# A change to a kernel

A Trainium2 kernel in Tile for eight cores. Each change is traced through the code before it is run; then its result is given, and at the end why.

## The inputs

From the reference program:

~~~python
kernel_name = 'mk_xattn_ffn_d2_seqx_r8_44d623'
~~~

The reference program's inputs, by name, type and shape, before any split over the cores:

~~~text
x: bfloat16 [32, 128, 128]
ctx_1024: bfloat16 [32, 120, 128]
L0_xattn_fm_w: bfloat16 [8, 8]
L0_xattn_fm_b: bfloat16 [8]
L0_xattn_fc_w: bfloat16 [128, 256]
L0_xattn_fc_b: bfloat16 [128]
L0_ffn_w_red: bfloat16 [128, 16]
L0_ffn_wg: bfloat16 [8, 16]
L0_ffn_w1: bfloat16 [8, 128, 512]
L0_ffn_b1: bfloat16 [8, 512]
L0_ffn_w2: bfloat16 [8, 512, 128]
L0_ffn_b2: bfloat16 [8, 128]
L1_xattn_ln_g: bfloat16 [128]
L1_xattn_ln_b: bfloat16 [128]
L1_xattn_cln_g: bfloat16 [128]
L1_xattn_cln_b: bfloat16 [128]
L1_xattn_Wq: bfloat16 [128, 1024]
L1_xattn_Wkv: bfloat16 [128, 128]
L1_xattn_Wo: bfloat16 [1024, 128]
L1_xattn_Wff1: bfloat16 [128, 1024]
L1_xattn_Wff2: bfloat16 [512, 128]
L1_ffn_router_w: bfloat16 [8, 128]
L1_ffn_w1: bfloat16 [8, 128, 512]
L1_ffn_w2: bfloat16 [8, 512, 128]
~~~

## The kernel

This version passes the check below. Lines that stand in the diff are not repeated here, as marked.

~~~python
# ... lines 1 to 6 stand in the diff
AX = mybir.AxisListType
PSUM = bass.MemoryType.PSUM
EPS = 1e-5
# ... lines 10 to 16 stand in the diff
def bc(ap, axis, shape):
    return ap.unsqueeze(axis).broadcast_to(shape)
def kernel(tc, ins, outs):
    from contextlib import ExitStack
    nc = tc.nc
    v, sc, pe, gp, sy = nc.vector, nc.scalar, nc.tensor, nc.gpsimd, nc.sync
    out = outs[0]
    with ExitStack() as es:
        W = es.enter_context(tc.tile_pool(name="w", bufs=1))
        A = es.enter_context(tc.tile_pool(name="act", bufs=1))
        R = es.enter_context(tc.tile_pool(name="rot", bufs=2))
        S = es.enter_context(tc.tile_pool(name="small", bufs=4))
        PB = es.enter_context(tc.tile_pool(name="pb", bufs=2, space=PSUM))
        PM = es.enter_context(tc.tile_pool(name="pm", bufs=4, space=PSUM))
        def pbig():
            return PB.tile([128, 1024], F32, name="big")
        def pmid(dt=F32):
            return PM.tile([128, 512 if dt == F32 else 1024], dt, name="mid")
        x_sb = A.tile([128, NB, D], BF, name="x_sb")
        c_sb = A.tile([K, NB, D], BF, name="c_sb")
        fmw = W.tile([8, 8], BF, name="fmw")
        fmb = W.tile([1, 8], BF, name="fmb")
        fcw = W.tile([128, 256], BF, name="fcw")
        fcb = W.tile([128, 128], BF, name="fcb")
# ... lines 41 to 47 stand in the diff
        wq = W.tile([128, 1024], BF, name="wq")
        wkv = W.tile([128, 128], BF, name="wkv")
        wo = W.tile([128, 8, 128], BF, name="wo")
        wff1 = W.tile([128, 1024], BF, name="wff1")
        wff2 = W.tile([128, 4, 128], BF, name="wff2")
# ... lines 53 to 93 stand in the diff
            mv = S.tile([P, n, 2], F32, name=nm + "mv")
            for i in range(n):
                v.bn_stats(out=st[:, i, :], in_=src[:, i, :])
            for i in range(n):
                v.bn_aggr(out=mv[:, i, :], in_=st[:, i, :])
            va = S.tile([P, n], F32, name=nm + "va")
            if kind == 1:
                v.tensor_scalar(out=va[:], in0=mv[:, :, 1], scalar1=EPS, scalar2=None, op0=ALU.add)
            else:
                v.tensor_scalar(out=va[:], in0=mv[:, :, 1], scalar1=1.0 + EPS, scalar2=EPS * EPS, op0=ALU.mult, op1=ALU.add)
            rstd = S.tile([P, n], F32, name=nm + "rs")
            gp.tensor_tensor(out=rstd[:], in0=va[:], in1=nhalf[0:P, 0:n], op=ALU.pow)
# ... lines 106 to 112 stand in the diff
        pe.matmul(pw[:, 0:8], lhsT=fmwr[:].rearrange("p h e -> p (h e)"), rhs=idb[0:8, 0:8], start=True, stop=True)
        wpm = W.tile([128, 2, 8], F32, name="wpm")
# ... lines 115 to 121 stand in the diff
            v.tensor_tensor(out=bdq[:, :, i].rearrange("p h s e -> p h (s e)"), in0=wb, in1=mb, op=ALU.mult)
            gp.tensor_tensor(out=bdqf[:, :, i].rearrange("p h s e -> p h (s e)"), in0=wb, in1=mb, op=ALU.mult)
        bdq_g = bdq[:].rearrange("p (g j) i s e -> p g (j i s e)", g=4)
        bdqf_g = bdqf[:].rearrange("p (g j) i s e -> p g (j i s e)", g=4)
        brow = W.tile([1, 8, 2, 8], BF, name="brow")
        v.tensor_copy(out=brow[:, :, 0], in_=bc(fmb[:], 1, [1, 8, 8]))
        v.tensor_scalar(out=brow[:, :, 1], in0=bc(fmb[:], 1, [1, 8, 8]), scalar1=-1.0, scalar2=None, op0=ALU.mult)
        pbi = pmid()
        pe.matmul(pbi[:, 0:1], lhsT=brow[:].rearrange("p a s e -> p (a s e)"), rhs=ones[:, 0:1], start=True, stop=True)
        bcol = W.tile([128, 1], F32, name="bcol")
# ... lines 132 to 184 stand in the diff
        for i in range(2):
# ... lines 186 to 196 stand in the diff
                ps4 = ps[:].rearrange("p (j g k) -> p j g k", j=2, g=4)
# ... lines 198 to 212 stand in the diff
                pe.transpose(pot[:, c * 128 : (c + 1) * 128], of[:, c * 128 : (c + 1) * 128], idb[:])
            oT = R.tile([128, 2, 128], BF, name="oT0")
            v.tensor_copy(out=oT[:].rearrange("p c q -> p (c q)"), in_=pot[:, 0:256])
# ... lines 216 to 229 stand in the diff
        wgn2 = W.tile([8, 1], F32, name="wgn2")
        v.tensor_tensor(out=wgs[:], in0=wgf[:], in1=wgf[:], op=ALU.mult)
        v.tensor_reduce(out=wgn2[:], in_=wgs[:], axis=AX.X, op=ALU.add)
        wgn = W.tile([8, 1], F32, name="wgn")
        v.tensor_scalar(out=wgn2[:], in0=wgn2[:], scalar1=1e-8, scalar2=None, op0=ALU.max)
        gp.tensor_tensor(out=wgn[:], in0=wgn2[:], in1=nhalf[0:8, 0:1], op=ALU.pow)
        v.tensor_scalar(out=wgs[:], in0=wgf[:], scalar1=wgn[:], scalar2=None, op0=ALU.mult)
        pg = pmid()
        pe.transpose(pg[0:16, 0:8], wgs[:], idf[0:8, 0:8])
        wgT = W.tile([16, 8], F32, name="wgT")
        v.tensor_copy(out=wgT[:], in_=pg[0:16, 0:8])
        pr = pmid(BF)
        pe.transpose(pr[0:16, 0:128], wred[:], idb[:])
        wredT = W.tile([16, 128], F32, name="wredT")
        v.tensor_copy(out=wredT[:], in_=pr[0:16, 0:128])
        pgm = pmid()
# ... lines 246 to 256 stand in the diff
        rwT = W.tile([128, 8], F32, name="rwT")
        v.tensor_copy(out=rwT[:], in_=prr[:, 0:8])
        vecf = W.tile([128, 4], F32, name="vecf")
        v.tensor_copy(out=vecf[:], in_=prr[:, 8:12])
        mvc, rsc = ln_stats(c_sb[:], NB, 1, "c1")
        cn = A.tile([K, NB, D], BF, name="cn")
        for b in range(NB):
            ln_apply(cn[:, b], c_sb[:, b], mvc, rsc, b)
        pcn = pmid(BF)
        for b in range(NB):
            pe.transpose(pcn[:, b * K : (b + 1) * K], cn[:, b, :], idb[0:K, 0:K])
# ... lines 268 to 274 stand in the diff
        gp.memset(KBD[:], 0.0)
        for s in range(2):
            v.tensor_copy(out=KBD[64 * s : 64 * s + 64, :, s, :], in_=pk1[64 * s : 64 * s + 64, 0:480].rearrange("p (b k) -> p b k", b=NB))
        VT = A.tile([K, NB, 65], BF, name="VT")
        gp.memset(VT[:, :, 64:65], 1.0)
        pv1 = pmid()
# ... lines 281 to 446 stand in the diff
            with tc.collective(replica_groups=[list(range(8))], shared_outs=[every[:]], sems=1) as cc:
                (recv,) = cc.sems
                cc.remote_dma_broadcast_einops(every[:], ob[:], remote_sem=recv, repeat="R p f -> S p R f")
# ... lines 450 to 452 stand in the diff
~~~

## The check

Each version is built for the chip and then run in the instruction-level simulator with its race detector on. The run must end, and the outputs must be finite and agree with the reference within bounds. A version can fail by a data race, a semaphore race, a deadlock, NaN or inf, wrong values, a read of memory that it has not written, or a refusal by the build. The simulator fills memory that was never written with NaN and refuses most reads of bytes that still belong to an earlier tile. Tile gives a tile its slot at its first write; tiles of one tag take their slots in the order in which the code first writes them, while other ready work may be reordered; a deadlock over slots is found when the kernel is built.

## Change 1, to the kernel above

~~~diff
--- before.py
+++ after.py
@@ -1,6 +1,8 @@
 import concourse.bass as bass
 from concourse import mybir
 F32 = mybir.dt.float32
+F32R = mybir.dt.float32r
+I32 = mybir.dt.int32
 BF = mybir.dt.bfloat16
 ALU = mybir.AluOpType
 AF = mybir.ActivationFunctionType
@@ -10,7 +12,7 @@
 NB, Q, K, D, H = 4, 128, 120, 128, 16
 SC0 = 1.0 / (128.0 ** 0.5)
 OFF0 = 60.0
-OFF1 = -10.0
+LIM = 1e30
 def input_shard_spec():
     s = (("core_a", "core_b", "hbm"), None, None)
     return {"x": s, "ctx_1024": s}
@@ -41,7 +43,8 @@
         wred = W.tile([128, 16], BF, name="wred")
         wg = W.tile([8, 16], BF, name="wg")
         w1 = W.tile([128, 8, 512], BF, name="w1")
-        b1r = W.tile([8, 512], BF, name="b1r")
+        w127 = W.tile([128, 8, 512], BF, name="w127")
+        w1p = W.tile([128, 8, 512], BF, name="w1p")
         w2 = W.tile([128, 8, 4, 128], BF, name="w2")
         b2 = W.tile([8, 128], BF, name="b2")
         vecr = W.tile([4, 128], BF, name="vecr")
@@ -53,41 +56,48 @@
         rw = W.tile([8, 128], BF, name="rw")
         m1 = W.tile([128, 8, 512], BF, name="m1")
         m2 = W.tile([128, 8, 4, 128], BF, name="m2")
+        idf = W.tile([128, 128], F32, name="idf")
+        gp.memset(idf[:], 0.0)
+        gp.affine_select(out=idf[:], in_=idf[:], pattern=[[-1, 128]], compare_op=ALU.not_equal, fill=1.0, base=0, channel_multiplier=1)
+        m16 = W.tile([128, 16], F32, name="m16")
+        gp.memset(m16[:], 1.0)
+        gp.affine_select(out=m16[:], in_=m16[:], pattern=[[-8, 16]], compare_op=ALU.is_ge, fill=0.0, base=0, channel_multiplier=1)
+        gp.affine_select(out=m16[:], in_=m16[:], pattern=[[8, 16]], compare_op=ALU.is_ge, fill=0.0, base=7, channel_multiplier=-1)
+        sy.dma_start(out=fmw[:], in_=ins["L0_xattn_fm_w"][:, :])
         sc.dma_start(out=c_sb[:], in_=ins["ctx_1024"].rearrange("b k d -> k b d"))
         sy.dma_start(out=x_sb[:], in_=ins["x"].rearrange("b q d -> q b d"))
-        gp.dma_start(out=fmw[:], in_=ins["L0_xattn_fm_w"][:, :])
-        sy.dma_start(out=fmb[:], in_=ins["L0_xattn_fm_b"][:].unsqueeze(0))
-        sc.dma_start(out=fcw[:], in_=ins["L0_xattn_fc_w"][:, :])
+        sc.dma_start(out=fmb[:], in_=ins["L0_xattn_fm_b"][:].unsqueeze(0))
+        sy.dma_start(out=fcw[:], in_=ins["L0_xattn_fc_w"][:, :])
         sy.dma_start(out=fcb[:], in_=ins["L0_xattn_fc_b"][:].partition_broadcast(128))
         sy.dma_start(out=wred[:], in_=ins["L0_ffn_w_red"][:, :])
         sy.dma_start(out=wg[:], in_=ins["L0_ffn_wg"][:, :])
         for i, n in enumerate(["ln_g", "ln_b", "cln_g", "cln_b"]):
             gp.dma_start(out=vecr[i : i + 1, :], in_=ins["L1_xattn_" + n][:].unsqueeze(0))
+        sy.dma_start(out=wkv[:], in_=ins["L1_xattn_Wkv"][:, :])
         sy.dma_start(out=w1[:], in_=ins["L0_ffn_w1"].rearrange("e d f -> d e f"))
-        sy.dma_start(out=b1r[:], in_=ins["L0_ffn_b1"][:, :])
+        sy.dma_start(out=w127[:], in_=ins["L0_ffn_w1"][:, 127, :].partition_broadcast(128))
+        sy.dma_start(out=w1p[127:128], in_=ins["L0_ffn_b1"][:, :].unsqueeze(0))
         sy.dma_start(out=w2[:], in_=ins["L0_ffn_w2"].rearrange("e (p c) d -> p e c d", c=4))
         sy.dma_start(out=b2[:], in_=ins["L0_ffn_b2"][:, :])
-        sy.dma_start(out=wkv[:], in_=ins["L1_xattn_Wkv"][:, :])
+        sy.dma_start(out=rw[:], in_=ins["L1_ffn_router_w"][:, :])
         sy.dma_start(out=wq[:], in_=ins["L1_xattn_Wq"][:, :])
         sy.dma_start(out=wff1[:], in_=ins["L1_xattn_Wff1"][:, :])
         sy.dma_start(out=wff2[:], in_=ins["L1_xattn_Wff2"].rearrange("(p c) d -> p c d", c=4))
         sy.dma_start(out=wo[:], in_=ins["L1_xattn_Wo"].rearrange("(c p) d -> p c d", p=128))
-        sy.dma_start(out=rw[:], in_=ins["L1_ffn_router_w"][:, :])
         sy.dma_start(out=m1[:], in_=ins["L1_ffn_w1"].rearrange("e d f -> d e f"))
         sy.dma_start(out=m2[:], in_=ins["L1_ffn_w2"].rearrange("e (p c) d -> p e c d", c=4))
-        idf = W.tile([128, 128], F32, name="idf")
-        gp.memset(idf[:], 0.0)
-        gp.affine_select(out=idf[:], in_=idf[:], pattern=[[-1, 128]], compare_op=ALU.not_equal, fill=1.0, base=0, channel_multiplier=1)
         idb = W.tile([128, 128], BF, name="idb")
         v.tensor_copy(out=idb[:], in_=idf[:])
         ones = W.tile([1, 128], BF, name="ones")
         v.memset(ones[:], 1.0)
-        m16 = W.tile([128, 16], F32, name="m16")
-        gp.memset(m16[:], 1.0)
-        gp.affine_select(out=m16[:], in_=m16[:], pattern=[[-8, 16]], compare_op=ALU.is_ge, fill=0.0, base=0, channel_multiplier=1)
-        gp.affine_select(out=m16[:], in_=m16[:], pattern=[[8, 16]], compare_op=ALU.is_ge, fill=0.0, base=7, channel_multiplier=-1)
+        onec = W.tile([128, 1], F32, name="onec")
+        v.memset(onec[:], 1.0)
         nhalf = W.tile([128, 4], F32, name="nhalf")
         v.memset(nhalf[:], -0.5)
+        off0 = W.tile([128, 1], F32, name="off0")
+        v.memset(off0[:], OFF0)
+        negm = W.tile([128, 1], F32, name="negm")
+        v.tensor_reduce(out=negm[:], in_=idf[:].rearrange("p (j r) -> p j r", j=4)[:, :, 16:32], axis=AX.XY, op=ALU.add, negate=True)
         def ln_stats(src, n, kind, nm):
             P = src.shape[0]
             st = S.tile([P, n, 6], F32, name=nm + "st")
@@ -106,7 +116,6 @@
             return mv, rstd
         def ln_apply(dst, src, mv, rstd, i):
             v.tensor_scalar(out=dst, in0=src, scalar1=mv[:, i, 0:1], scalar2=rstd[:, i : i + 1], op0=ALU.subtract, op1=ALU.mult)
-        mv0, rs0 = ln_stats(x_sb[:], NB, 1, "x0")
         fmwr = W.tile([8, 16, 8], BF, name="fmwr")
         v.tensor_copy(out=fmwr[:], in_=bc(fmw[:], 1, [8, 16, 8]))
         pw = pmid()
@@ -115,7 +124,7 @@
         v.tensor_copy(out=wpm[:, 0], in_=pw[:, 0:8])
         v.tensor_scalar(out=wpm[:, 1], in0=pw[:, 0:8], scalar1=-1.0, scalar2=None, op0=ALU.mult)
         bdq = W.tile([128, 16, 2, 2, 8], BF, name="bdq")
-        bdqf = W.tile([128, 16, 2, 2, 8], F32, name="bdqf")
+        bdqf = W.tile([128, 16, 2, 2, 8], F32R, name="bdqf")
         mb = bc(m16[:], 2, [128, 16, 16])
         wb = bc(wpm[:].rearrange("p s e -> p (s e)"), 1, [128, 16, 16])
         for i in range(2):
@@ -132,53 +141,57 @@
         v.tensor_copy(out=bcol[:], in_=pbi[:, 0:1])
         bvrow = W.tile([1, 16, 8], BF, name="bvrow")
         v.tensor_copy(out=bvrow[:], in_=bc(fmb[:], 1, [1, 16, 8]))
-        negm = W.tile([128, 1], F32, name="negm")
-        v.tensor_reduce(out=negm[:], in_=idf[:].rearrange("p (j r) -> p j r", j=4)[:, :, 16:32], axis=AX.XY, op=ALU.add, negate=True)
         cT = A.tile([128, NB, K], BF, name="cT")
         pct = pmid(BF)
         for b in range(NB):
             pe.transpose(pct[:, b * K : (b + 1) * K], c_sb[:, b, :], idb[0:K, 0:K])
         v.tensor_copy(out=cT[:], in_=pct[:, 0 : NB * K].rearrange("p (b k) -> p b k", b=NB))
-        QT = []
-        for hf in range(2):
-            xnT = R.tile([128, 2 * Q], F32, name="xn0T")
+        mv0, rs0 = ln_stats(x_sb[:], NB, 1, "x0")
+        KT = [A.tile([128, 4, 2, K], BF, name="KT%d" % h) for h in range(2)]
+        QT = [A.tile([128, 4, 2 * Q], BF, name="QT%d" % h) for h in range(2)]
+        VF = A.tile([K, NB, H, 17], BF, name="VF")
+        gp.memset(VF[:, :, :, 16:17], 1.0)
+        def kfeat(h):
+            rh = cT[:, 2 * h : 2 * h + 2].rearrange("p b k -> p (b k)")
+            for gq in range(2):
+                pk = pmid()
+                for gg in range(2):
+                    pe.matmul(pk[:, gg * 240 : (gg + 1) * 240], lhsT=bdq_g[:, gq * 2 + gg], rhs=rh, start=True, stop=True)
+                kf = R.tile([128, 4, K], F32, name="kf")
+                sc.activation(out=kf[:].rearrange("p b k -> p (b k)"), in_=pk[:, 0:480], func=AF.Exp, bias=bcol[:])
+                km = S.tile([128, 4], F32, name="km")
+                v.tensor_reduce(out=km[:], in_=kf[:], axis=AX.X, op=ALU.max)
+                kd = R.tile([128, 4, K], F32, name="kd")
+                gp.tensor_tensor(out=kd[:], in0=kf[:], in1=bc(km[:], 2, [128, 4, K]), op=ALU.subtract)
+                kh = R.tile([128, 4, K], BF, name="kh")
+                sc.copy(out=kh[:], in_=kd[:])
+                v.scalar_tensor_tensor(out=KT[h][:, 2 * gq : 2 * gq + 2].rearrange("p g b k -> p (g b k)"), in0=kh[:].rearrange("p b k -> p (b k)"), scalar=negm[:], in1=kd[:].rearrange("p b k -> p (b k)"), op0=ALU.mult, op1=ALU.add)
+        def qfeat(h):
+            xnT = R.tile([128, 2 * Q], F32R, name="xn0T")
             px = pmid()
             for i in range(2):
-                b = 2 * hf + i
+                b = 2 * h + i
                 xn = R.tile([128, D], F32, name="xn0")
                 ln_apply(xn[:], x_sb[:, b], mv0, rs0, b)
                 pe.transpose(px[:, i * 128 : (i + 1) * 128], xn[:], idf[:])
             v.tensor_copy(out=xnT[:], in_=px[:, 0:256])
-            qt = A.tile([128, 4, 2 * Q], BF, name="QT%d" % hf)
-            for gp2 in range(2):
+            for gq in range(2):
                 pq = pmid()
                 for gg in range(2):
-                    pe.matmul(pq[:, gg * 256 : (gg + 1) * 256], lhsT=bdqf_g[:, gp2 * 2 + gg], rhs=xnT[:], start=True, stop=True)
-                sc.activation(out=qt[:, gp2 * 2 : gp2 * 2 + 2].rearrange("p g q -> p (g q)"), in_=pq[:], func=AF.Exp, bias=bcol[:])
-            QT.append(qt)
-        KT = A.tile([128, 4, NB, K], BF, name="KT")
-        for g in range(4):
-            pk = pmid()
-            pe.matmul(pk[:, 0:480], lhsT=bdq_g[:, g], rhs=cT[:].rearrange("p b k -> p (b k)"), start=True, stop=True)
-            kf = R.tile([128, NB, K], F32, name="kf")
-            sc.activation(out=kf[:].rearrange("p b k -> p (b k)"), in_=pk[:, 0:480], func=AF.Exp, bias=bcol[:])
-            km = S.tile([128, NB], F32, name="km")
-            v.tensor_reduce(out=km[:], in_=kf[:], axis=AX.X, op=ALU.max)
-            kd = R.tile([128, NB, K], F32, name="kd")
-            gp.tensor_tensor(out=kd[:], in0=kf[:], in1=bc(km[:], 2, [128, NB, K]), op=ALU.subtract)
-            kh = R.tile([128, NB, K], BF, name="kh")
-            v.tensor_copy(out=kh[:], in_=kd[:])
-            v.scalar_tensor_tensor(out=KT[:, g].rearrange("p b k -> p (b k)"), in0=kh[:].rearrange("p b k -> p (b k)"), scalar=negm[:], in1=kd[:].rearrange("p b k -> p (b k)"), op0=ALU.mult, op1=ALU.add)
-        VF = A.tile([K, NB, H, 17], BF, name="VF")
-        gp.memset(VF[:, :, :, 16:17], 1.0)
-        pv = pmid()
-        for b in range(NB):
-            pe.matmul(pv[0:K, b * 128 : (b + 1) * 128], lhsT=cT[:, b], rhs=bdq[:, :, 0, 0, :], start=True, stop=False)
-            pe.matmul(pv[0:K, b * 128 : (b + 1) * 128], lhsT=ones[:, 0:K], rhs=bvrow[:].rearrange("p h e -> p (h e)"), start=False, stop=True)
-        pvv = pv[0:K, :].rearrange("p (b h e) -> p (b h) e", b=NB, h=H)
-        VFf = VF[:].rearrange("p b h e -> p (b h) e")
-        sc.activation(out=VFf[:, :, 0:8], in_=pvv, func=AF.Exp)
-        sc.activation(out=VFf[:, :, 8:16], in_=pvv, func=AF.Exp, scale=-1.0)
+                    pe.matmul(pq[:, gg * 256 : (gg + 1) * 256], lhsT=bdqf_g[:, gq * 2 + gg], rhs=xnT[:], start=True, stop=True)
+                sc.activation(out=QT[h][:, gq * 2 : gq * 2 + 2].rearrange("p g q -> p (g q)"), in_=pq[:], func=AF.Exp, bias=bcol[:])
+        def vfeat():
+            pv = pmid()
+            for b in range(NB):
+                pe.matmul(pv[0:K, b * 128 : (b + 1) * 128], lhsT=cT[:, b], rhs=bdq[:, :, 0, 0, :], start=True, stop=False)
+                pe.matmul(pv[0:K, b * 128 : (b + 1) * 128], lhsT=ones[:, 0:K], rhs=bvrow[:].rearrange("p h e -> p (h e)"), start=False, stop=True)
+            pvv = pv[0:K, :].rearrange("p (b h e) -> p (b h) e", b=NB, h=H)
+            VFf = VF[:].rearrange("p b h e -> p (b h) e")
+            sc.activation(out=VFf[:, :, 0:8], in_=pvv, func=AF.Exp)
+            sc.activation(out=VFf[:, :, 8:16], in_=pvv, func=AF.Exp, scale=-1.0)
+        kfeat(0)
+        qfeat(0)
+        vfeat()
         xb = A.tile([128, NB, D], F32, name="xb")
         gp.tensor_tensor(out=xb[:], in0=x_sb[:], in1=bc(fcb[:], 1, [128, NB, D]), op=ALU.add)
         pf = pmid(BF)
@@ -186,11 +199,23 @@
             pe.transpose(pf[:, i * 128 : (i + 1) * 128], fcw[:, i * 128 : (i + 1) * 128], idb[:])
         fcT = W.tile([128, 2, 128], BF, name="fcT")
         v.tensor_copy(out=fcT[:], in_=pf[:, 0:256].rearrange("p (c d) -> p c d", c=2))
-        RC0 = A.tile([128, NB, 16], F32, name="RC0")
-        RC1 = A.tile([128, NB, 16], F32, name="RC1")
-        def attn0(b, x1t, i):
-            qt = QT[b // 2]
-            qs = (b % 2) * Q
+        RC = A.tile([128, 2, NB, 16], F32, name="RC")
+        X1 = [A.tile([128, 2, D], F32, name="X1_%d" % h) for h in range(2)]
+        def attn0(b, slow=None):
+            h, i = b // 2, b % 2
+            qt, kt = QT[h], KT[h]
+            qs = i * Q
+            if slow:
+                mx = S.tile([128, 2, 2, 4], BF, name="smx")
+                for jp in range(2):
+                    ps = pbig()
+                    ps4 = ps[:].rearrange("p (j g k) -> p j g k", j=2, g=4)
+                    for g in range(4):
+                        for jj in range(2):
+                            j = jp * 2 + jj
+                            pe.matmul(ps4[:, jj, g, 0:K], lhsT=qt[32 * j : 32 * j + 32, g, qs : qs + Q], rhs=kt[32 * j : 32 * j + 32, g, i, :], start=True, stop=True)
+                    v.tensor_reduce(out=mx[:, jp], in_=ps4[:, :, :, 0:K], axis=AX.X, op=ALU.max, negate=True)
+                nmt = slow_nmt(mx[:].rearrange("p a j g -> p (a j g)"), slow)
             ET = R.tile([K, 4, 4, Q], BF, name="ET")
             for jp in range(2):
                 ps = pbig()
@@ -198,15 +223,20 @@
                 for g in range(4):
                     for jj in range(2):
                         j = jp * 2 + jj
-                        pe.matmul(ps4[0:K, jj, g, :], lhsT=KT[32 * j : 32 * j + 32, g, b, :], rhs=qt[32 * j : 32 * j + 32, g, qs : qs + Q], start=True, stop=True)
-                sc.activation(out=ET[:, 2 * jp : 2 * jp + 2], in_=ps4[0:K], func=AF.Exp, scale=SC0, bias=off0[0:K])
+                        pe.matmul(ps4[0:K, jj, g, :], lhsT=kt[32 * j : 32 * j + 32, g, i, :], rhs=qt[32 * j : 32 * j + 32, g, qs : qs + Q], start=True, stop=not slow)
+                        if slow:
+                            pe.matmul(ps4[0:K, jj, g, :], lhsT=slow["sel"][:, j * 4 + g], rhs=nmt[:], start=False, stop=True)
+                if slow:
+                    sc.activation(out=ET[:, 2 * jp : 2 * jp + 2], in_=ps4[0:K], func=AF.Exp, scale=SC0)
+                else:
+                    sc.activation(out=ET[:, 2 * jp : 2 * jp + 2], in_=ps4[0:K], func=AF.Exp, scale=SC0, bias=off0[0:K])
             po = pmid()
             po3 = po[:, 0 : 16 * 17].rearrange("p (h e) -> p h e", h=16)
-            for h in range(16):
-                pe.matmul(po3[:, h, :], lhsT=ET[:, h % 4, h // 4, :], rhs=VF[:, b, h, :], start=True, stop=True)
-            v.reciprocal(out=RC0[:, b], in_=po3[:, :, 16])
+            for hh in range(16):
+                pe.matmul(po3[:, hh, :], lhsT=ET[:, hh % 4, hh // 4, :], rhs=VF[:, b, hh, :], start=True, stop=True)
+            v.reciprocal(out=RC[:, 0, b], in_=po3[:, :, 16])
             o = R.tile([128, 16, 16], BF, name="o0")
-            v.tensor_tensor(out=o[:], in0=po3[:, :, 0:16], in1=bc(RC0[:, b], 2, [128, 16, 16]), op=ALU.mult)
+            v.tensor_tensor(out=o[:], in0=po3[:, :, 0:16], in1=bc(RC[:, 0, b], 2, [128, 16, 16]), op=ALU.mult)
             pot = pmid(BF)
             of = o[:].rearrange("p h e -> p (h e)")
             for c in range(2):
@@ -216,14 +246,182 @@
             pa = pmid()
             for c in range(2):
                 pe.matmul(pa[:, 0:128], lhsT=oT[:, c], rhs=fcT[:, c], start=(c == 0), stop=(c == 1))
-            v.tensor_tensor(out=x1t[:, i], in0=pa[:, 0:128], in1=xb[:, b], op=ALU.add)
-        off0 = W.tile([128, 1], F32, name="off0")
-        v.memset(off0[:], OFF0)
-        off1 = W.tile([128, 1], F32, name="off1")
-        v.memset(off1[:], OFF1)
-        X1 = [A.tile([128, 2, D], F32, name="X1_%d" % h) for h in range(2)]
-        for b in range(NB):
-            attn0(b, X1[b // 2], b % 2)
+            v.tensor_tensor(out=X1[h][:, i], in0=pa[:, 0:128], in1=xb[:, b], op=ALU.add)
+        def slow_nmt(mx, slow):
+            pt = pmid(BF)
+            pe.transpose(pt[0:16, 0:128], mx, idb[:])
+            nmt = R.tile([128, Q], BF, name="nmt")
+            gp.memset(nmt[:], 0.0)
+            v.tensor_copy(out=nmt[0:16, :], in_=pt[0:16, 0:128])
+            return nmt
+        T0 = [A.tile([128, 2, 128], BF, name="T0_%d" % h) for h in range(2)]
+        for h in range(2):
+            gp.memset(T0[h][:], 1.0)
+        T1 = [A.tile([128, 2, 128], BF, name="T1_%d" % h) for h in range(2)]
+        T2 = [A.tile([128, 2, 128], BF, name="T2_%d" % h) for h in range(2)]
+        def norm_T(src, kind, T, rows, wantf, gb=None):
+            mv, rs = ln_stats(src[:], 2, kind, "h")
+            Tf = R.tile([128, 2, 128], F32, name="Tf") if wantf else None
+            p = pmid()
+            for i in range(2):
+                xn = R.tile([128, D], F32, name="xnf")
+                ln_apply(xn[:], src[:, i], mv, rs, i)
+                pe.transpose(p[:, i * 128 : (i + 1) * 128], xn[:], idf[:])
+            p3 = p[:, 0:256].rearrange("p (b q) -> p b q", b=2)
+            if wantf:
+                v.tensor_copy(out=Tf[:], in_=p3)
+            if gb is not None:
+                v.tensor_scalar(out=T[0:rows], in0=p3[0:rows], scalar1=gb[0], scalar2=gb[1], op0=ALU.mult, op1=ALU.add)
+            else:
+                v.tensor_copy(out=T[0:rows], in_=p3[0:rows])
+            return Tf
+        def moe_dense(T, wa, wb, comb, acc):
+            Tflat = T[:].rearrange("p b q -> p (b q)")
+            for e in range(8):
+                hT = R.tile([128, 4, 256], BF, name="hT")
+                ph = pbig()
+                for c in range(4):
+                    pe.matmul(ph[:, c * 256 : (c + 1) * 256], lhsT=wa[:, e, c::4], rhs=Tflat, start=True, stop=True)
+                sc.activation(out=hT[:].rearrange("p c q -> p (c q)"), in_=ph[:], func=AF.Gelu)
+                py = pmid()
+                for b in range(2):
+                    for c in range(4):
+                        pe.matmul(py[:, b * 128 : (b + 1) * 128], lhsT=hT[:, c, b * 128 : (b + 1) * 128], rhs=wb[:, e, c], start=(c == 0), stop=(c == 3))
+                for b in range(2):
+                    v.scalar_tensor_tensor(out=acc[:, b], in0=py[:, b * 128 : (b + 1) * 128], scalar=comb[:, b, e : e + 1], in1=acc[:, b], op0=ALU.mult, op1=ALU.add)
+        def ffn0_pre(h):
+            Tf = norm_T(X1[h], 1, T0[h], 127, True)
+            pl = pmid()
+            for b in range(2):
+                pe.matmul(pl[:, b * 8 : (b + 1) * 8], lhsT=Tf[:, b], rhs=gateM[:], start=True, stop=True)
+            lg = S.tile([128, 2, 8], F32, name="lg0")
+            v.tensor_copy(out=lg[:], in_=pl[:, 0:16].rearrange("p (b e) -> p b e", b=2))
+            nmx = S.tile([128, 2], F32, name="nmx")
+            v.tensor_reduce(out=nmx[:], in_=lg[:], axis=AX.X, op=ALU.max)
+            ex = S.tile([128, 2, 8], F32, name="ex0")
+            v.tensor_tensor(out=ex[:], in0=lg[:], in1=bc(nmx[:], 2, [128, 2, 8]), op=ALU.subtract)
+            th = S.tile([128, 2, 8], F32, name="th0")
+            sc.activation(out=th[:], in_=ex[:], func=AF.Tanh, scale=0.5)
+            v.tensor_scalar(out=th[:], in0=th[:], scalar1=-0.5, scalar2=0.5, op0=ALU.mult, op1=ALU.add)
+            v.reciprocal(out=th[:], in_=th[:])
+            den = S.tile([128, 2], F32, name="den0")
+            v.tensor_reduce(out=den[:], in_=th[:], axis=AX.X, op=ALU.add)
+            v.tensor_scalar(out=den[:], in0=den[:], scalar1=-8.0, scalar2=None, op0=ALU.add)
+            score = S.tile([128, 2], F32, name="score")
+            v.reciprocal(out=score[:], in_=den[:])
+            comb = S.tile([128, 2, 8], F32, name="comb0")
+            v.tensor_scalar(out=ex[:], in0=ex[:], scalar1=0.0, scalar2=None, op0=ALU.is_ge)
+            v.tensor_tensor(out=comb[:], in0=ex[:], in1=bc(score[:], 2, [128, 2, 8]), op=ALU.mult)
+            cb = S.tile([128, 2, 8], BF, name="combb")
+            v.tensor_copy(out=cb[:], in_=comb[:])
+            pc = pmid(BF)
+            for b in range(2):
+                pe.transpose(pc[0:8, b * 128 : (b + 1) * 128], cb[:, b], idb[:])
+            cT_ = S.tile([8, 256], BF, name="combT")
+            v.tensor_copy(out=cT_[:], in_=pc[0:8, 0:256])
+            pbb = pmid()
+            for b in range(2):
+                pe.matmul(pbb[:, b * 128 : (b + 1) * 128], lhsT=cT_[:, b * 128 : (b + 1) * 128], rhs=b2[:], start=True, stop=True)
+            v.tensor_tensor(out=X1[h][:], in0=pbb[:, 0:256].rearrange("p (b d) -> p b d", b=2), in1=X1[h][:], op=ALU.add)
+            return comb
+        QPt = [A.tile([128, 8, 2, Q], BF, name="QP%d" % h) for h in range(2)]
+        PRt = [A.tile([128, 4, 256], BF, name="PR%d" % h) for h in range(2)]
+        def l1_pre(h):
+            norm_T(X1[h], 2, T1[h], 128, False, gb=(vecf[:, 0:1], vecf[:, 1:2]))
+            Tf = T1[h][:].rearrange("p b q -> p (b q)")
+            QP, PR = QPt[h], PRt[h]
+            for hp in range(4):
+                p = pmid()
+                for i in range(2):
+                    pe.matmul(p[:, i * 256 : (i + 1) * 256], lhsT=wq[:, (2 * hp + i) * 128 : (2 * hp + i + 1) * 128], rhs=Tf, start=True, stop=True)
+                dst = QP[:, 2 * hp : 2 * hp + 2].rearrange("p a b q -> p (a b q)")
+                if hp % 2:
+                    sc.copy(out=dst, in_=p[:])
+                else:
+                    v.tensor_copy(out=dst, in_=p[:])
+            for cp in range(2):
+                pg_ = pmid()
+                for i in range(2):
+                    c = 2 * cp + i
+                    pe.matmul(pg_[:, i * 256 : (i + 1) * 256], lhsT=wff1[:, 512 + c : 1024 : 4], rhs=Tf, start=True, stop=True)
+                th = R.tile([128, 512], F32, name="th")
+                sc.activation(out=th[:], in_=pg_[:], func=AF.Tanh, scale=0.5)
+                u = R.tile([128, 512], F32, name="u")
+                v.scalar_tensor_tensor(out=u[:], in0=th[:], scalar=1.0, in1=pg_[:], op0=ALU.add, op1=ALU.mult)
+                ph_ = pmid()
+                for i in range(2):
+                    c = 2 * cp + i
+                    pe.matmul(ph_[:, i * 256 : (i + 1) * 256], lhsT=wff1[:, c:512:4], rhs=Tf, start=True, stop=True)
+                v.scalar_tensor_tensor(out=PR[:, 2 * cp : 2 * cp + 2].rearrange("p c q -> p (c q)"), in0=u[:], scalar=0.5, in1=ph_[:], op0=ALU.mult, op1=ALU.mult)
+        def l1_attn(b, slow=None):
+            h, i = b // 2, b % 2
+            QP, PR = QPt[h], PRt[h]
+            if slow:
+                mx = S.tile([128, 2, 8], BF, name="smx1")
+                for u_ in range(2):
+                    ps = pbig()
+                    ps5 = ps[:].rearrange("p (a i s k) -> p a i s k", a=2, i=2, s=2)
+                    for k in range(4):
+                        pe.matmul(ps5[:, k // 2, k % 2, :, 0:K], lhsT=QP[:, u_ * 4 + k, i], rhs=KBD[:, b], start=True, stop=True)
+                    v.tensor_reduce(out=mx[:, u_], in_=ps[:].rearrange("p (h k) -> p h k", h=8)[:, :, 0:K], axis=AX.X, op=ALU.max, negate=True)
+                nmt = slow_nmt(mx[:].rearrange("p u h -> p (u h)"), slow)
+            ET = R.tile([K, 2, 2, 4, Q], BF, name="ET1")
+            for u_ in range(2):
+                ps = pbig()
+                ps4 = ps[:].rearrange("p (s i q) -> p s i q", s=2, i=4)
+                for s in range(2):
+                    pe.matmul(ps4[0:K, s], lhsT=KBD[:, b, s], rhs=QP[:, u_ * 4 : u_ * 4 + 4, i], start=True, stop=not slow)
+                    if slow:
+                        for k in range(4):
+                            pe.matmul(ps4[0:K, s, k], lhsT=slow["sel"][:, (u_ * 4 + k) * 2 + s], rhs=nmt[:], start=False, stop=(k == 3))
+                sc.activation(out=ET[:, u_], in_=ps4[0:K], func=AF.Exp, scale=0.125)
+            pza = pmid()
+            o1 = R.tile([128, 16, 64], BF, name="o1")
+            pos = []
+            for u_ in range(2):
+                po = pmid()
+                for k in range(8):
+                    pe.matmul(po[:, k * 64 : (k + 1) * 64], lhsT=ET[:, u_, k % 2, k // 2], rhs=VT[:, b, 0:64], start=True, stop=True)
+                    pe.matmul(pza[:, 128 + u_ * 8 + k : 128 + u_ * 8 + k + 1], lhsT=ET[:, u_, k % 2, k // 2], rhs=VT[:, b, 64:65], start=True, stop=True)
+                pos.append(po)
+            v.reciprocal(out=RC[:, 1, b], in_=pza[:, 128:144])
+            for u_ in range(2):
+                v.tensor_tensor(out=o1[:, u_ * 8 : u_ * 8 + 8], in0=pos[u_][:].rearrange("p (h e) -> p h e", h=8), in1=bc(RC[:, 1, b, u_ * 8 : u_ * 8 + 8], 2, [128, 8, 64]), op=ALU.mult)
+            pot = pmid(BF)
+            o1f = o1[:].rearrange("p h e -> p (h e)")
+            for c in range(8):
+                pe.transpose(pot[:, c * 128 : (c + 1) * 128], o1f[:, c * 128 : (c + 1) * 128], idb[:])
+            oT = R.tile([128, 8, 128], BF, name="oT1")
+            sc.copy(out=oT[:].rearrange("p c q -> p (c q)"), in_=pot[:])
+            for c in range(4):
+                pe.matmul(pza[:, 0:128], lhsT=PR[:, c, i * 128 : (i + 1) * 128], rhs=wff2[:, c], start=(c == 0), stop=False)
+            for c in range(8):
+                pe.matmul(pza[:, 0:128], lhsT=oT[:, c], rhs=wo[:, c], start=False, stop=(c == 7))
+            v.tensor_tensor(out=X1[h][:, i], in0=pza[:, 0:128], in1=X1[h][:, i], op=ALU.add)
+        def ffn1_pre(h):
+            Tf = norm_T(X1[h], 1, T2[h], 128, True)
+            pl = pmid()
+            for b in range(2):
+                pe.matmul(pl[:, b * 8 : (b + 1) * 8], lhsT=Tf[:, b], rhs=rwT[:], start=True, stop=True)
+            lg = S.tile([128, 2, 8], F32, name="lg1")
+            v.tensor_copy(out=lg[:], in_=pl[:, 0:16].rearrange("p (b e) -> p b e", b=2))
+            t8 = S.tile([128, 2, 8], F32, name="t8")
+            for b in range(2):
+                v.max(out=t8[:, b], in_=lg[:, b])
+            dd = S.tile([128, 2], F32, name="dd")
+            v.tensor_tensor(out=dd[:], in0=t8[:, :, 0], in1=t8[:, :, 1], op=ALU.subtract)
+            tt = S.tile([128, 2], F32, name="tt")
+            sc.activation(out=tt[:], in_=dd[:], func=AF.Tanh, scale=0.5)
+            wt = S.tile([128, 2, 2], F32, name="wt")
+            v.tensor_scalar(out=wt[:, :, 0], in0=tt[:], scalar1=0.5, scalar2=0.5, op0=ALU.mult, op1=ALU.add)
+            v.tensor_scalar(out=wt[:, :, 1], in0=tt[:], scalar1=-0.5, scalar2=0.5, op0=ALU.mult, op1=ALU.add)
+            comb = S.tile([128, 2, 8], F32, name="comb1")
+            cm2 = S.tile([128, 2, 8], F32, name="cm2")
+            for k, dst in ((0, comb), (1, cm2)):
+                v.tensor_tensor(out=dst[:], in0=lg[:], in1=t8[:, :, k : k + 1].broadcast_to([128, 2, 8]), op=ALU.is_equal)
+                v.tensor_tensor(out=dst[:], in0=dst[:], in1=wt[:, :, k : k + 1].broadcast_to([128, 2, 8]), op=ALU.mult)
+            v.tensor_tensor(out=comb[:], in0=comb[:], in1=cm2[:], op=ALU.add)
+            return comb
         wgf = W.tile([8, 16], F32, name="wgf")
         v.tensor_copy(out=wgf[:], in_=wg[:])
         wgs = W.tile([8, 16], F32, name="wgs")
@@ -246,11 +444,16 @@
         pe.matmul(pgm[:, 0:8], lhsT=wredT[:], rhs=wgT[:], start=True, stop=True)
         gateM = W.tile([128, 8], F32, name="gateM")
         v.tensor_copy(out=gateM[:], in_=pgm[:, 0:8])
-        pb1 = pmid(BF)
-        for c in range(4):
-            pe.transpose(pb1[:, c * 8 : c * 8 + 8], b1r[:, c::4], idb[0:8, 0:8])
-        b1T = W.tile([128, 4, 8], F32, name="b1T")
-        v.tensor_copy(out=b1T[:], in_=pb1[:, 0:32].rearrange("p (c e) -> p c e", c=4))
+        attn0(0)
+        attn0(1)
+        kfeat(1)
+        qfeat(1)
+        comb0 = [None, None]
+        comb0[0] = ffn0_pre(0)
+        attn0(2)
+        attn0(3)
+        for e in range(8):
+            gp.tensor_tensor(out=w1p[0:127, e], in0=w1[0:127, e], in1=w127[0:127, e], op=ALU.subtract)
         prr = pmid(BF)
         pe.transpose(prr[:, 0:8], rw[:], idb[0:8, 0:8])
         pe.transpose(prr[:, 8:12], vecr[:], idb[0:4, 0:4])
@@ -268,7 +471,7 @@
         cnT = A.tile([128, NB, K], BF, name="cnT")
         v.tensor_scalar(out=cnT[:].rearrange("p b k -> p (b k)"), in0=pcn[:, 0 : NB * K], scalar1=vecf[:, 2:3], scalar2=vecf[:, 3:4], op0=ALU.mult, op1=ALU.add)
         wkk = W.tile([128, 2, 64], BF, name="wkk")
-        v.tensor_copy(out=wkk[:], in_=bc(wkv[:, 0:64], 1, [128, 2, 64]))
+        gp.tensor_copy(out=wkk[:], in_=bc(wkv[:, 0:64], 1, [128, 2, 64]))
         pk1 = pmid()
         pe.matmul(pk1[:, 0:480], lhsT=wkk[:].rearrange("p s e -> p (s e)"), rhs=cnT[:].rearrange("p b k -> p (b k)"), start=True, stop=True)
         KBD = A.tile([128, NB, 2, K], BF, name="KBD")
@@ -281,166 +484,50 @@
         for b in range(NB):
             pe.matmul(pv1[0:K, b * 64 : (b + 1) * 64], lhsT=cnT[:, b], rhs=wkv[:, 64:128], start=True, stop=True)
         v.tensor_copy(out=VT[:, :, 0:64], in_=pv1[0:K, 0:256].rearrange("p (b e) -> p b e", b=NB))
-        def norm_T(src, kind, nm, wantf, gb=None):
-            mv, rs = ln_stats(src[:], 2, kind, "h")
-            T = A.tile([128, 2, 128], BF, name=nm)
-            Tf = A.tile([128, 2, 128], F32, name=nm + "f") if wantf else None
-            p = pmid()
-            for i in range(2):
-                xn = R.tile([128, D], F32, name="xnf")
-                ln_apply(xn[:], src[:, i], mv, rs, i)
-                pe.transpose(p[:, i * 128 : (i + 1) * 128], xn[:], idf[:])
-            p3 = p[:, 0:256].rearrange("p (b q) -> p b q", b=2)
-            if gb is not None:
-                v.tensor_scalar(out=T[:], in0=p3, scalar1=gb[0], scalar2=gb[1], op0=ALU.mult, op1=ALU.add)
-            else:
-                v.tensor_copy(out=T[:], in_=p3)
-            if wantf:
-                v.tensor_copy(out=Tf[:], in_=p3)
-            return T, Tf
-        def moe_dense(T, wa, ba, wb, comb, acc):
-            Tflat = T[:].rearrange("p b q -> p (b q)")
-            for e in range(8):
-                hT = R.tile([128, 4, 256], BF, name="hT")
-                ph = pbig()
-                for c in range(4):
-                    pe.matmul(ph[:, c * 256 : (c + 1) * 256], lhsT=wa[:, e, c::4], rhs=Tflat, start=True, stop=True)
-                if ba is None:
-                    sc.activation(out=hT[:].rearrange("p c q -> p (c q)"), in_=ph[:], func=AF.Gelu)
-                else:
-                    for c in range(4):
-                        sc.activation(out=hT[:, c], in_=ph[:, c * 256 : (c + 1) * 256], func=AF.Gelu, bias=ba[:, c, e : e + 1])
-                py = pmid()
-                for b in range(2):
-                    for c in range(4):
-                        pe.matmul(py[:, b * 128 : (b + 1) * 128], lhsT=hT[:, c, b * 128 : (b + 1) * 128], rhs=wb[:, e, c], start=(c == 0), stop=(c == 3))
-                for b in range(2):
-                    v.scalar_tensor_tensor(out=acc[:, b], in0=py[:, b * 128 : (b + 1) * 128], scalar=comb[:, b, e : e + 1], in1=acc[:, b], op0=ALU.mult, op1=ALU.add)
-        def ffn0_pre(h):
-            T, Tf = norm_T(X1[h], 1, "T0_%d" % h, True)
-            pl = pmid()
-            for b in range(2):
-                pe.matmul(pl[:, b * 8 : (b + 1) * 8], lhsT=Tf[:, b], rhs=gateM[:], start=True, stop=True)
-            lg = S.tile([128, 2, 8], F32, name="lg0")
-            v.tensor_copy(out=lg[:], in_=pl[:, 0:16].rearrange("p (b e) -> p b e", b=2))
-            nmx = S.tile([128, 2], F32, name="nmx")
-            v.tensor_reduce(out=nmx[:], in_=lg[:], axis=AX.X, op=ALU.max)
-            ex = S.tile([128, 2, 8], F32, name="ex0")
-            v.tensor_tensor(out=ex[:], in0=lg[:], in1=bc(nmx[:], 2, [128, 2, 8]), op=ALU.subtract)
-            exx = S.tile([128, 2, 8], F32, name="exx0")
-            sc.activation(out=exx[:], in_=ex[:], func=AF.Exp)
-            den = S.tile([128, 2], F32, name="den0")
-            v.tensor_reduce(out=den[:], in_=exx[:], axis=AX.X, op=ALU.add)
-            score = S.tile([128, 2], F32, name="score")
-            v.reciprocal(out=score[:], in_=den[:])
-            comb = S.tile([128, 2, 8], F32, name="comb0")
-            v.tensor_scalar(out=ex[:], in0=ex[:], scalar1=0.0, scalar2=None, op0=ALU.is_ge)
-            v.tensor_tensor(out=comb[:], in0=ex[:], in1=bc(score[:], 2, [128, 2, 8]), op=ALU.mult)
-            cb = S.tile([128, 2, 8], BF, name="combb")
-            v.tensor_copy(out=cb[:], in_=comb[:])
-            pc = pmid(BF)
-            for b in range(2):
-                pe.transpose(pc[0:8, b * 128 : (b + 1) * 128], cb[:, b], idb[:])
-            cT_ = S.tile([8, 256], BF, name="combT")
-            v.tensor_copy(out=cT_[:], in_=pc[0:8, 0:256])
-            pbb = pmid()
-            for b in range(2):
-                pe.matmul(pbb[:, b * 128 : (b + 1) * 128], lhsT=cT_[:, b * 128 : (b + 1) * 128], rhs=b2[:], start=True, stop=True)
-            v.tensor_tensor(out=X1[h][:], in0=pbb[:, 0:256].rearrange("p (b d) -> p b d", b=2), in1=X1[h][:], op=ALU.add)
-            return T, comb
-        pre = [ffn0_pre(h) for h in range(2)]
-        for h in range(2):
-            moe_dense(pre[h][0], w1, b1T, w2, pre[h][1], X1[h])
-        def l1_pre(h):
-            T, _ = norm_T(X1[h], 2, "T1_%d" % h, False, gb=(vecf[:, 0:1], vecf[:, 1:2]))
-            Tf = T[:].rearrange("p b q -> p (b q)")
-            QP = A.tile([128, 8, 2, Q], BF, name="QP%d" % h)
-            for hp in range(4):
-                p = pmid()
+        comb0[1] = ffn0_pre(1)
+        moe_dense(T0[0], w1p, w2, comb0[0], X1[0])
+        l1_pre(0)
+        moe_dense(T0[1], w1p, w2, comb0[1], X1[1])
+        l1_attn(0)
+        l1_pre(1)
+        l1_attn(1)
+        l1_attn(2)
+        comb1 = [None, None]
+        comb1[0] = ffn1_pre(0)
+        l1_attn(3)
+        RCf = RC[:].rearrange("p l b h -> p (l b h)")
+        ck = S.tile([128, 2], F32, name="ck")
+        v.tensor_reduce(out=ck[:, 0:1], in_=RCf, axis=AX.X, op=ALU.max)
+        v.tensor_reduce(out=ck[:, 1:2], in_=RCf, axis=AX.X, op=ALU.min)
+        v.tensor_scalar(out=ck[:, 0:1], in0=ck[:, 0:1], scalar1=LIM, scalar2=None, op0=ALU.is_gt)
+        v.tensor_scalar(out=ck[:, 1:2], in0=ck[:, 1:2], scalar1=1.0 / LIM, scalar2=None, op0=ALU.is_lt)
+        pck = pmid()
+        pe.matmul(pck[0:1, 0:2], lhsT=onec[:], rhs=ck[:], start=True, stop=True)
+        cki = S.tile([1, 1], I32, name="cki")
+        v.tensor_reduce(out=cki[:], in_=pck[0:1, 0:2], axis=AX.X, op=ALU.add)
+        comb1[1] = ffn1_pre(1)
+        CB = [A.tile([128, 2, 8], F32, name="CB%d" % h) for h in range(2)]
+        gp.tensor_copy(out=CB[1][:], in_=comb1[1][:])
+        moe_dense(T2[0], m1, m2, comb1[0], X1[0])
+        bad = nc.values_load(cki[0:1, 0:1], min_val=0, max_val=256, skip_runtime_bounds_check_because="a count of at most 2 * 128 flags")
+        with tc.If(bad > 0):
+            sel = W.tile([128, 16, K], BF, name="sel")
+            v.tensor_copy(out=sel[:], in_=bc(idb[:, 0:16], 2, [128, 16, K]))
+            slow = {"sel": sel}
+            for b in range(NB):
+                attn0(b, slow)
+            for h in range(2):
+                moe_dense(T0[h], w1p, w2, ffn0_pre(h), X1[h])
+            for h in range(2):
+                l1_pre(h)
                 for i in range(2):
-                    pe.matmul(p[:, i * 256 : (i + 1) * 256], lhsT=wq[:, (2 * hp + i) * 128 : (2 * hp + i + 1) * 128], rhs=Tf, start=True, stop=True)
-                v.tensor_copy(out=QP[:, 2 * hp : 2 * hp + 2].rearrange("p a b q -> p (a b q)"), in_=p[:])
-            PR = A.tile([128, 4, 256], BF, name="PR%d" % h)
-            for cp in range(2):
-                pg_ = pmid()
-                for i in range(2):
-                    c = 2 * cp + i
-                    pe.matmul(pg_[:, i * 256 : (i + 1) * 256], lhsT=wff1[:, 512 + c : 1024 : 4], rhs=Tf, start=True, stop=True)
-                th = R.tile([128, 512], F32, name="th")
-                sc.activation(out=th[:], in_=pg_[:], func=AF.Tanh, scale=0.5)
-                u = R.tile([128, 512], F32, name="u")
-                v.scalar_tensor_tensor(out=u[:], in0=th[:], scalar=1.0, in1=pg_[:], op0=ALU.add, op1=ALU.mult)
-                ph_ = pmid()
-                for i in range(2):
-                    c = 2 * cp + i
-                    pe.matmul(ph_[:, i * 256 : (i + 1) * 256], lhsT=wff1[:, c:512:4], rhs=Tf, start=True, stop=True)
-                v.scalar_tensor_tensor(out=PR[:, 2 * cp : 2 * cp + 2].rearrange("p c q -> p (c q)"), in0=u[:], scalar=0.5, in1=ph_[:], op0=ALU.mult, op1=ALU.mult)
-            return QP, PR
-        def l1_attn(h, i, QP, PR):
-            b = 2 * h + i
-            ET = R.tile([K, 2, 2, 4, Q], BF, name="ET1")
-            for u_ in range(2):
-                ps = pbig()
-                ps4 = ps[:].rearrange("p (s i q) -> p s i q", s=2, i=4)
-                for s in range(2):
-                    pe.matmul(ps4[0:K, s], lhsT=KBD[:, b, s], rhs=QP[:, u_ * 4 : u_ * 4 + 4, i], start=True, stop=True)
-                sc.activation(out=ET[:, u_], in_=ps4[0:K], func=AF.Exp, scale=0.125, bias=off1[0:K])
-            pz = pmid()
-            o1 = R.tile([128, 16, 64], BF, name="o1")
-            pos = []
-            for u_ in range(2):
-                po = pmid()
-                for k in range(8):
-                    pe.matmul(po[:, k * 64 : (k + 1) * 64], lhsT=ET[:, u_, k % 2, k // 2], rhs=VT[:, b, 0:64], start=True, stop=True)
-                    pe.matmul(pz[:, u_ * 8 + k : u_ * 8 + k + 1], lhsT=ET[:, u_, k % 2, k // 2], rhs=VT[:, b, 64:65], start=True, stop=True)
-                pos.append(po)
-            v.reciprocal(out=RC1[:, b], in_=pz[:, 0:16])
-            for u_ in range(2):
-                v.tensor_tensor(out=o1[:, u_ * 8 : u_ * 8 + 8], in0=pos[u_][:].rearrange("p (h e) -> p h e", h=8), in1=bc(RC1[:, b, u_ * 8 : u_ * 8 + 8], 2, [128, 8, 64]), op=ALU.mult)
-            pot = pmid(BF)
-            o1f = o1[:].rearrange("p h e -> p (h e)")
-            for c in range(8):
-                pe.transpose(pot[:, c * 128 : (c + 1) * 128], o1f[:, c * 128 : (c + 1) * 128], idb[:])
-            oT = R.tile([128, 8, 128], BF, name="oT1")
-            sc.copy(out=oT[:].rearrange("p c q -> p (c q)"), in_=pot[:])
-            pa = pmid()
-            for c in range(4):
-                pe.matmul(pa[:, 0:128], lhsT=PR[:, c, i * 128 : (i + 1) * 128], rhs=wff2[:, c], start=(c == 0), stop=False)
-            for c in range(8):
-                pe.matmul(pa[:, 0:128], lhsT=oT[:, c], rhs=wo[:, c], start=False, stop=(c == 7))
-            v.tensor_tensor(out=X1[h][:, i], in0=pa[:, 0:128], in1=X1[h][:, i], op=ALU.add)
-        for h in range(2):
-            QP, PR = l1_pre(h)
-            for i in range(2):
-                l1_attn(h, i, QP, PR)
-        def ffn1_pre(h):
-            T, Tf = norm_T(X1[h], 1, "T2_%d" % h, True)
-            pl = pmid()
-            for b in range(2):
-                pe.matmul(pl[:, b * 8 : (b + 1) * 8], lhsT=Tf[:, b], rhs=rwT[:], start=True, stop=True)
-            lg = S.tile([128, 2, 8], F32, name="lg1")
-            v.tensor_copy(out=lg[:], in_=pl[:, 0:16].rearrange("p (b e) -> p b e", b=2))
-            t8 = S.tile([128, 2, 8], F32, name="t8")
-            for b in range(2):
-                v.max(out=t8[:, b], in_=lg[:, b])
-            dd = S.tile([128, 2], F32, name="dd")
-            v.tensor_tensor(out=dd[:], in0=t8[:, :, 0], in1=t8[:, :, 1], op=ALU.subtract)
-            tt = S.tile([128, 2], F32, name="tt")
-            sc.activation(out=tt[:], in_=dd[:], func=AF.Tanh, scale=0.5)
-            wt = S.tile([128, 2, 2], F32, name="wt")
-            v.tensor_scalar(out=wt[:, :, 0], in0=tt[:], scalar1=0.5, scalar2=0.5, op0=ALU.mult, op1=ALU.add)
-            v.tensor_scalar(out=wt[:, :, 1], in0=tt[:], scalar1=-0.5, scalar2=0.5, op0=ALU.mult, op1=ALU.add)
-            comb = S.tile([128, 2, 8], F32, name="comb1")
-            cm2 = S.tile([128, 2, 8], F32, name="cm2")
-            for k, dst in ((0, comb), (1, cm2)):
-                v.tensor_tensor(out=dst[:], in0=lg[:], in1=t8[:, :, k : k + 1].broadcast_to([128, 2, 8]), op=ALU.is_equal)
-                v.tensor_tensor(out=dst[:], in0=dst[:], in1=wt[:, :, k : k + 1].broadcast_to([128, 2, 8]), op=ALU.mult)
-            v.tensor_tensor(out=comb[:], in0=comb[:], in1=cm2[:], op=ALU.add)
-            return T, comb
-        pre = [ffn1_pre(h) for h in range(2)]
+                    l1_attn(2 * h + i, slow)
+            c0 = ffn1_pre(0)
+            moe_dense(T2[0], m1, m2, c0, X1[0])
+            c1 = ffn1_pre(1)
+            gp.tensor_copy(out=CB[1][:], in_=c1[:])
         outv = out.rearrange("(r b) q d -> q r b d", r=8)
-        for h in range(2):
-            moe_dense(pre[h][0], m1, None, m2, pre[h][1], X1[h])
+        def gather(h):
             ob = A.tile([128, 2 * D], BF, name="ob%d" % h)
             v.tensor_copy(out=ob[:], in_=X1[h][:].rearrange("p b d -> p (b d)"))
             every = A.tile([128, 8, 2 * D], BF, name="every%d" % h)
@@ -450,3 +537,6 @@
                 cc.wait_inc(recv, 16, acquire=[every[:]])
             for i, q_ in enumerate((sy, sc)):
                 q_.dma_start(out=outv[:, :, 2 * h + i], in_=every[:, :, i * 128 : (i + 1) * 128])
+        gather(0)
+        moe_dense(T2[1], m1, m2, CB[1], X1[1])
+        gather(1)
~~~

### Trace

1. Hunks in order.
 - Header: adds `F32R`, `I32`, `LIM`; drops `OFF1`.
 - Weights: `b1r` becomes `w127` and `w1p`, 8 KiB per partition each.
 - Setup: `idf`, `m16`, `negm`, `off0` move up; `onec` is new; DMA queues and order change.
 - `bdqf` and `xnT` become F32R.
 - `kfeat`, `qfeat`, `vfeat` replace loops; `KT` splits per half.
 - `attn0` gains `slow`; `RC0`/`RC1` merge into `RC`; `slow_nmt` is new.
 - `norm_T`, `moe_dense`, `ffn0_pre`, `l1_pre`, `l1_attn`, `ffn1_pre` move up; `pza` merges `pz` and `pa`.
 - Schedule: halves interleave; a flag count feeds `tc.If`; `gather` follows.

2. Space. The six expert tiles (`w1`, `w127`, `w1p`, `w2`, `m1`, `m2`) take 48 KiB. `QP` adds 2 × 4 KiB, `every` 2 × 4 KiB, `ET` and `ET1` 4 × 4 KiB, and the other tiles are 4 KiB or less. That is under the roughly 208 KiB usable per partition. PSUM is 2 × 2 + 4 = 8 banks, unchanged.

3. Does `w1p` have every row? Rows 0 to 126 come from `gp.tensor_tensor(out=w1p[0:127, e], ...)` for e = 0..7, and row 127 from the DMA of `L0_ffn_b1`, shape [1, 8, 512]. The two are disjoint and both precede `moe_dense(T0[0], w1p, ...)`. `T0` is memset to 1.0, then `T[0:rows]` with rows = 127 leaves row 127 at 1. All compute operands here start at partition 0.

4. Is the bias fold correct? Kind 1 normalization has no gain, so the 128 normalized values sum to zero and x127 is minus the sum of the rest. Then Σ x_d(w_d − w127) over d < 127, plus 1·b1, equals the old product plus bias. The subtraction rounds to bf16, with error of the size already made by the bf16 activations. The gate still uses the full fp32 `Tf`, copied from all 128 rows.

5. `kfeat`. For h = 0, gq = 0: two matmuls of 240 columns fill `pk[:, 0:480]`, 1920 bytes of one bank, each with start and stop. The layout is (gg, b, k). `km` has four maxima, one per (g, b), as the old [128, NB] per g had. The output slice `KT[h][:, 0:2]` flattens to 480 in the same order. gq = 1 fills 2:4, and h = 1 runs before `attn0(2)`.

6. `qfeat`. Both matmul operands are F32R tiles, written as that dtype by `gp.tensor_tensor` and `v.tensor_copy`. N is 256. The results pass through Exp into bf16. `bdqf` has no other reader, so no dtype mix arises. What precision the chip gives this dtype the Trainium skill does not say; the bf16 result limits what can be lost.

7. Names at call time. `gateM` is set just before `attn0(0)`, ahead of `ffn0_pre(0)`. `rwT`, `vecf`, `KBD` and `VT` are written before the first `l1_pre` or `l1_attn`. `slow_nmt` and `X1` exist before any `attn0` call. `CB[0]` is never written and never read.

8. `pza`: do its groups disturb each other? Columns 128..143 are single matmuls with start and stop. Start clears bits over the whole bank, but the Trainium skill's PSUM page says data stays, and none of these columns is accumulated later. `v.reciprocal` reads them; the later `pza[:, 0:128]` chain has start only at c = 0, then eleven adds with no other start in that bank. The reciprocal and the chain meet in one bank on two engines, and Tile orders same-bank pairs within a tensor.

9. Slots of `mid` in `l1_attn`. First writes run `po`(0), `pza`, `po`(1), `pot`. With four slots all four can be live; `pot` waits on nothing after itself, and both `po` tiles end at the `o1` products. The old body used five tiles. `ps` alternates over two `big` slots, each released by its Exp or reduce. No cycle.

10. The tanh rewrite. With t = tanh(ex/2), `th` = (1 − t)/2, its reciprocal is 2/(1 − t) = exp(ex) + 1. The sum less 8 is Σ exp(ex). At ex very negative, `th` is 1 and contributes 0; at the maximum it contributes 1, so `den` is at least 1 and no division by zero appears.

11. Dropping the −10 offset in layer 1. It cancels in the ratio. Both numerator and denominator use the same `ET`, and Exp would need an argument near 88 to overflow; denominators beyond 1e30 are flagged through `RC`.

12. The flags. `RC` is [128, 2, 4, 16]; four `attn0` and four `l1_attn` calls write all 128 columns before `RCf` is read. `ck` is 0 or 1, the ones matmul gives counts up to 128, and the reduce writes I32 `cki`. Could the builder reject an add into I32, or a bf16 max in `smx`? The I32 output is four bytes wide and holds exact small counts, and a max accumulates nothing. The builder's exact test is not visible, which leaves some risk.

13. The branch. If taken, is its state fresh? `attn0(b, slow)` rewrites `X1[h][:, i]` from `xb`, so earlier in-place additions vanish; the remaining chain is repeated for both halves through `moe_dense(T2[0], ...)`, and `CB[1]` is replaced. On the untaken side `CB[1]` already holds `comb1[1]`. The tags `comb0` and `comb1` are each written four times at most, against four slots.

14. Slow indices. `mx` flattens to jp·8 + jj·4 + g = j·4 + g, matching `sel[:, j * 4 + g]`. In layer 1, h = u·8 + k·2 + s matches `(u_ * 4 + k) * 2 + s`. `nmt` is zeroed, then rows 0:16 filled, so the full-height matmul reads no unwritten bytes. In `attn0` a 32-row matmul and then a 128-row one add in one bank: the second includes the first's row group, and the Trainium skill's TensorE page has matmuls start and finish in program order. Each g group closes before the next start.

15. Collectives. `gather(0)` and `gather(1)` stand outside the branch and in the same order on all cores, so a core taking the branch only arrives late. Each has its own `every` tile and `recv`, with a wait for 16 unchanged. The second half's experts touch `X1[1]` only, so they may overlap the first gather.

16. Weighing: no place yields a certain fault. The riskiest new access is the dynamic one through `cki` and the merged `pza` bank; the first is closed by the write of `cki` before `values_load`, the second by start appearing only at c = 0 after the reciprocal. Residual doubt lies in builder checks on the reduces and in the added bf16 rounding. The forecast is that this version passes.

Verdict before the run: it passes the check (chance of passing: 75 in 100).

### Result

The version was refused by the build.

~~~text
ValueError: Not accumulating in float32! This might be a precision bug. Fix or silence `with nc.allow_low_precision(reason=...):`
~~~

## Trying a fix

Step 12 already named this doubt. `v.tensor_reduce(out=cki[:], ..., op=ALU.add)` is the first printed reduce whose output is I32, so the message's float32 is missing there. It needs an F32 sum and then a copy into I32. The bf16 maxima `smx` and `smx1` get the same form, their rounding moved later.

~~~diff
--- before.py
+++ after.py
@@ -207,5 +207,5 @@
             qs = i * Q
             if slow:
-                mx = S.tile([128, 2, 2, 4], BF, name="smx")
+                mx = S.tile([128, 2, 2, 4], F32, name="smx")
                 for jp in range(2):
                     ps = pbig()
@@ -250,5 +250,7 @@
         def slow_nmt(mx, slow):
             pt = pmid(BF)
-            pe.transpose(pt[0:16, 0:128], mx, idb[:])
+            mxb = S.tile([128, 16], BF, name="smxb")
+            v.tensor_copy(out=mxb[:], in_=mx)
+            pe.transpose(pt[0:16, 0:128], mxb[:], idb[:])
             nmt = R.tile([128, Q], BF, name="nmt")
             gp.memset(nmt[:], 0.0)
@@ -358,5 +360,5 @@
             QP, PR = QPt[h], PRt[h]
             if slow:
-                mx = S.tile([128, 2, 8], BF, name="smx1")
+                mx = S.tile([128, 2, 8], F32, name="smx1")
                 for u_ in range(2):
                     ps = pbig()
@@ -505,5 +507,7 @@
         pe.matmul(pck[0:1, 0:2], lhsT=onec[:], rhs=ck[:], start=True, stop=True)
         cki = S.tile([1, 1], I32, name="cki")
-        v.tensor_reduce(out=cki[:], in_=pck[0:1, 0:2], axis=AX.X, op=ALU.add)
+        ckf = S.tile([1, 1], F32, name="ckf")
+        v.tensor_reduce(out=ckf[:], in_=pck[0:1, 0:2], axis=AX.X, op=ALU.add)
+        v.tensor_copy(out=cki[:], in_=ckf[:])
         comb1[1] = ffn1_pre(1)
         CB = [A.tile([128, 2, 8], F32, name="CB%d" % h) for h in range(2)]
~~~

Every printed reduce now writes F32, and the count, at most 256, converts to I32 exactly. The transpose still gets 16 bf16 columns that match `idb`. The new tiles take a few hundred bytes at most, and each is read right after its write. What remains is a second fault that the refusal hid, for instance in the dynamic branch, in the F32R operands or in the reordered slots. Chance of passing: 77 in 100.

The patched version passed the check.

The run confirms that the refusal is gone and that this version, not run on a chip, stays within bounds. The patch cures the fault for the check: the sum is formed in F32 and only an exact count is converted. It takes back nothing of the change. No run tested the `smx`, `smx1` and `mxb` lines alone, so nothing shows that the bf16 maxima needed mending. The message names no line, and the patch changed both kinds of reduce together. That the `cki` reduce is the refused one rests on the message's word "accumulating", which fits an add and not a max.

## Why change 1 failed

The deciding rule comes from the message: a `tensor_reduce` that sums does so in float32, unless the code explicitly allows low precision. Before the change, every printed add reduction wrote an F32 tile, and no int32 tile existed. The values were never in danger: the Trainium skill's VectorE page gives fp32 compute, exact for integers below 2^24.

On a chip. The build refuses this version, so no program exists and nothing reaches a chip.

The trace in hindsight. Step 12 reached the deciding line and leaned the wrong way, leaving only "some risk". It answered its own question with an output that "is four bytes wide and holds exact small counts". Width and exactness were taken as grounds to accept it, but int32 is not float32 whatever its width. Step 16's "no place yields a certain fault" is false for the same line. Going through every `op=ALU.add` reduction and reading its output dtype would have left `cki` as the only one not F32. The same step set the bf16 outputs apart because a max accumulates nothing. The patched version moved those to F32 as well, so its pass does not test that distinction.

Step 9 is right that the old `l1_attn` used five tiles (`pz`, two `po`, `pot` and `pa`), but its four for the new body holds only on the fast path; with `slow`, `slow_nmt` adds `pt`. This does not affect the result.

To carry over. When a change adds a sum by `tensor_reduce`, read the dtype of its output tile: unless the code explicitly allows low precision, this builder refuses such a sum when it does not accumulate in float32, such as the add into int32 here, however small and exact the values are. Sum into float32 and convert in a separate copy.
